# A change to a kernel

A Trainium2 kernel in raw Bass. Each change is traced through the code before it is run; then its result is given, and at the end why.

## The inputs

From the reference program:

~~~python
kernel_name = 'mk_sandwich_d2_jaxref_r8_be8f3e'
~~~

The reference program's inputs, by name, type and shape:

~~~text
L0_attn_x: float32 [4, 1024, 128]
L0_attn_Wqkv: float32 [384, 128]
L0_attn_Wout: float32 [128, 128]
L0_ffn_w_ln1: float32 [128]
L0_ffn_Wq: float32 [128, 1024]
L0_ffn_Wkva: float32 [128, 48]
L0_ffn_Wkvb: float32 [16, 512]
L0_ffn_Wo: float32 [1024, 128]
L0_ffn_w_ln2: float32 [128]
L0_ffn_Wgate: float32 [128, 8]
L0_ffn_expert_bias: float32 [8]
L0_ffn_Wg: float32 [8, 128, 64]
L0_ffn_Wu: float32 [8, 128, 64]
L0_ffn_Wd: float32 [8, 64, 128]
L0_ffn_sWg: float32 [1, 128, 64]
L0_ffn_sWu: float32 [1, 128, 64]
L0_ffn_sWd: float32 [1, 64, 128]
L1_attn_w_qkv: float32 [128, 384]
L1_ffn_U1: float32 [128, 32]
L1_ffn_V1: float32 [32, 512]
L1_ffn_b1: float32 [512]
L1_ffn_U2: float32 [512, 32]
L1_ffn_V2: float32 [32, 128]
L1_ffn_b2: float32 [128]
~~~

## The kernel

This version passes the check below. Parts that the changes do not touch are left out, as marked.

~~~python
from contextlib import ExitStack
import concourse.bass as bass
from concourse import mybir
import numpy as np
P = 128
F32 = mybir.dt.float32
BF16 = mybir.dt.bfloat16
ALU = mybir.AluOpType
ACT = mybir.ActivationFunctionType
AX_X = mybir.AxisListType.X
BATCH, T, C = 4, 1024, 128
TOK = BATCH * T
# ... lines 13 to 15 left out
HALVES = T // CH
KB = T // P
HEADS, QUAD = 16, 4
NQ = HEADS // QUAD
# ... lines 20 to 22 left out
UNITS = ROWS_P * QUAD
VW = 32
EPS = 1e-5
BASE = 1
# ... lines 27 to 29 left out
LAT, ROPE, MD = 16, 32, 48
EXPERTS, TOPK, INNER = 8, 2, 64
PAIRS = EXPERTS // 2
# ... lines 33 to 66 left out
def build(nc, ins, consts, out):
    stack = ExitStack()
    with stack:
# ... lines 70 to 72 left out
        def sem(name):
            phase_sems.append(nc.alloc_semaphore(name=name))
            nc.sync.sem_inc(phase_sems[-1], BASE)
            return phase_sems[-1]
        def end_phase():
            nc.clear_and_free_semaphores(phase_sems)
            phase_sems.clear()
# ... lines 80 to 82 left out
        def wait_alone(eng, semaphore, value, *others):
            pairs = [(x, v + BASE if isinstance(v, int) else eng.to_reg(v + BASE))
                     for x, v in ((semaphore, value), *others)]
            eng.wait_ge(semaphore, BASE + 1)
            for x, v in pairs:
                eng.wait_ge(x, v)
        q8_d = scratch("q8_d", [ITEMS, 2, 3, 8, 2, T], BF16)
        k8_d = scratch("k8_d", [ITEMS, 2, 3, 8, 2, T], BF16)
        v8_d = scratch("v8_d", [TOK, HEADS * VW])
        qm_d = scratch("qm_d", [ITEMS, 3, MD, QUAD, T], BF16)
        km_d = scratch("km_d", [BATCH, 3, MD, T], BF16)
        vm_d = scratch("vm_d", [TOK, VW])
        mx_d = scratch("mx_d", [ITEMS, 3, QUAD, T], BF16)
        o_d = scratch("o_d", [ITEMS, P, T])
# ... lines 97 to 106 left out
        wabs = sb("wabs", [C, NQ // 2, 2, LAT, QUAD])
        wout_m = sb("wout_m", [P, 2, C])
        ps = stack.enter_context(nc.psum_tensor("ps", [P, 8, UNIT], F32))
        pmax = sb("pmax", [P, QUAD, KB, 2])
        mx_sb = sb("mx_sb", [P, 2, QUAD * KB])
        m_parts = sb("m_parts", [QUAD * KB, 2, 3, P], BF16)
        m_rest = sb("m_rest", [QUAD * KB, P])
        o_sb = sb("o_sb", [P, 1, T])
        kterm_d = [scratch(f"kterm{c}_d", [BATCH, 2 * MD, T], BF16) for c in range(3)]
        ctx = dict(nc=nc, sb=sb, sem=sem, ps=ps, stack=stack)
        NB = 4
        q_buf = sb("q_buf", [P, NB, 3 * QUAD * T], BF16)
        k_buf = sb("k_buf", [P, NB, 3 * T], BF16)
        v_buf = sb("v_buf", [P, NB, KB * QUAD * VW])
        pr_buf = sb("pr_buf", [P, 12, UNIT])
        area = q_buf[:, :, :].rearrange("p a b -> p (a b)").bitcast(F32)
# ... lines 123 to 143 left out
        with nc.Block() as block:
# ... lines 145 to 164 left out
            def _(pe):
                pe.wait_ge(ld_w, 16 * (1 + len(w_sb)) + BASE)
                for h in range(HEADS):
                    mm = nc.tensor.matmul(ps[:, 0, h * LAT:(h + 1) * LAT], w_sb["wq_nope"][:, h, :],
                                          w_sb["wkvb_z"][:, h, (h % 8) * LAT:(h % 8 + 1) * LAT],
                                          start=True, stop=True)
                mm.then_inc(fold_mm, 1)
                for half in range(2):
                    for h in range(8):
                        hh = 8 * half + h
                        mm = nc.tensor.matmul(ps[:, 1 + half, 0:C], w_sb["wkvb_z"][:, hh, :],
                                              w_sb["wo_nope"][:, hh, :], start=(h == 0), stop=(h == 7))
                mm.then_inc(fold_mm, 1)
            @block.vector
            def _(dve):
                dve.wait_ge(fold_mm, 1 + BASE)
                for half in range(2):
                    for qd in range(2):
                        nc.vector.tensor_copy(
                            wabs[:, half, qd, :, :],
                            ps[:, 0, (half * 8 + qd * 4) * LAT:(half * 8 + qd * 4 + 4) * LAT]
                            .rearrange("p (h r) -> p r h", h=QUAD))
# ... lines 187 to 257 left out
        def project_heads8(name, wq, wk, wv):
# ... lines 259 to 276 left out
            with nc.Block() as block:
# ... lines 278 to 301 left out
                    with pool.Fori(0, BATCH) as b:
                        for u in range(2):
                            norm.inverse(pool, b, u)
                        for u in range(2):
                            for s in range(2):
                                pool.wait_ge(s_p2, 4 * b + 2 * u + s + 1 + BASE)
                                nc.gpsimd.tensor_tensor(parts[:, u, s, 2, :], rest[:, u, s, :], parts[:, u, s, 1, :],
                                                        ALU.subtract).then_inc(s_p3, 1)
                @block.tensor
                def _(pe):
                    with pe.Fori(0, BATCH) as b:
                        for u in range(2):
                            pe.wait_ge(norm.s_out, 2 * b + u + 1 + BASE)
                            pe.wait_ge(s_xT, 2 * b + BASE)
                            transpose_chunk(u, xn[:, u, :, :]).then_inc(s_T, 1)
                        for u in range(2):
                            pe.wait_ge(s_xT, 2 * b + u + 1 + BASE)
                            pe.wait_ge(s_r1, 4 * b + BASE)
                            for s, w in enumerate((wq, wk)):
                                nc.tensor.matmul(ps[:, 2 + 2 * s + u, :], w, xnT[:, u, :], start=True, stop=True)\
                                    .then_inc(s_qk, 1)
                            pe.wait_ge(s_vp, 2 * b + BASE)
                            for t in range(CT):
                                mm = nc.tensor.matmul(ps[:, 6 + u, t * P:(t + 1) * P], xnT[:, u, t * P:(t + 1) * P],
                                                      wv, start=True, stop=True)
                            mm.then_inc(s_v, 1)
                @block.scalar
                def _(act):
                    with act.Fori(0, BATCH) as b:
                        for u in range(2):
                            act.wait_ge(s_T, 2 * b + u + 1 + BASE)
                            act.wait_ge(s_v, 2 * b + BASE)
                            nc.scalar.activation(xnT[:, u, :], ps[:, u, :], ACT.Copy).then_inc(s_xT, 1)
                        for u in range(2):
                            act.wait_ge(s_st[u], 16 * 7 * b + BASE)
                            for s in range(2):
                                act.wait_ge(s_qk, 4 * b + 2 * u + s + 1 + BASE)
                                nc.scalar.activation(parts[:, u, s, 0, :], ps[:, 2 + 2 * s + u, :], ACT.Copy)\
                                    .then_inc(s_p1, 1)
                            for s in range(2):
                                act.wait_ge(s_r1, 4 * b + 2 * u + s + 1 + BASE)
                                nc.scalar.activation(parts[:, u, s, 1, :], rest[:, u, s, :], ACT.Copy)\
                                    .then_inc(s_p2, 1)
                @block.sync
                def _(sp):
                    sp.wait_ge(s_pad, 2 + BASE)
                    with sp.Fori(0, BATCH) as b:
                        for u in range(2):
                            sp.wait_ge(s_vp, 2 * b + u + 1 + BASE)
                            sp.dma_start(
                                v8_d[bass.ds(b * T + u * CH, CH), :].rearrange("(t p) w -> p t w", p=P),
                                v_pad[:, u, :, :, :].rearrange("p t h w -> p t (h w)")).then_inc(s_st[u], 16)
                            sp.wait_ge(s_p3, 4 * b + 2 * u + 2 + BASE)
                            for s, d in enumerate((q8_d, k8_d)):
                                for part in range(3):
                                    sp.dma_start(
                                        d[bass.ds(b * NQ, NQ), :, part, :, :, u * CH:(u + 1) * CH]
                                        .rearrange("n a d h t -> n a (d h) t"),
                                        parts[:, u, s, part, :]).then_inc(s_st[u], 16)
                    for u in range(2):
                        sp.wait_ge(s_st[u], 16 * 7 * BATCH + BASE)
        def attention(name, scale, latent, has_max, clip):
            S_BANKS, M_BANKS = 3, 2
# ... lines 365 to 371 stand in the diff
                vs = v_buf[:, :, 0:KB * VW].rearrange("p n (k w) -> p n k w", k=KB)
            else:
                vs = v_buf[:, :, :].rearrange("p n (k w) -> p n k w", k=KB)
            nm = name
            s_ld = [sem(f"{nm}_ld{s}") for s in range(NB)]
            s_mrow = [sem(f"{nm}_mrow{s}") for s in range(NB)]
            s_s = sem(nm + "_s")
            s_e = sem(nm + "_e")
            s_clip = sem(nm + "_clip")
            s_sel = sem(nm + "_sel")
            s_pv = sem(nm + "_pv")
            s_oc = sem(nm + "_oc")
            s_ost = sem(nm + "_ost")
            s_m = sem(nm + "_m")
            s_mr = sem(nm + "_mr")
            s_pm = sem(nm + "_pm")
            s_mT = sem(nm + "_mT")
            s_m1 = sem(nm + "_m1")
            s_m2 = sem(nm + "_m2")
            s_m3 = sem(nm + "_m3")
# ... lines 392 to 399 stand in the diff
            DIAGS = diags_before[-1]
            def m_events(n, t, last):
                k = t + LEAD
                off, k = 1 + k // UNITS, k % UNITS
                if last is not None and last + off >= ITEMS:
                    return []
                return [(off, k)]
            def slot(i, off=0):
                return (i + off) % NB
            def uses(b, i, off=0):
                return b + (i + off) // NB + 1
            def run_items(eng, item, first=None):
                if first is not None:
                    first()
                with eng.Fori(0, BATCH - 1) as b:
                    for i in range(NQ):
                        item(b, i, None)
                for i in range(NQ):
                    item(BATCH - 1, i, (BATCH - 1) * NQ + i)
            with nc.Block() as block:
                @block.sync
                def _(sp):
                    def load(b, i, off):
                        s = slot(i, off)
                        n = b * NQ + i + off
                        if latent:
                            for c in range(3):
                                for hf in range(2):
                                    t = 2 * c + hf
                                    sp.dma_start(qs[48 * hf:48 * hf + MD, s, c, :, :],
                                                 qm_d[bass.ds(n, 1), QTERM[t], :, :, :]
                                                 .rearrange("n r h t -> (n r) h t")).then_inc(s_ld[s], 16)
                            seq = b + (i + off) // NQ
                            for c in range(3):
                                sp.dma_start(ks[0:2 * MD, s, c, :],
                                             kterm_d[c][bass.ds(seq, 1), :, :]
                                             .rearrange("n r t -> (n r) t")).then_inc(s_ld[s], 16)
                            sp.dma_start(vs[:, s, :, :],
                                         vm_d[bass.ds(seq * T, T), :].rearrange("(k p) w -> p k w", p=P))\
                                .then_inc(s_ld[s], 16)
                        else:
                            seq = b + (i + off) // NQ
# ... lines 442 to 448 stand in the diff
                                    sp.dma_start(
# ... lines 450 to 455 stand in the diff
                    def maxima(b, i, off):
                        n = b * NQ + i + off
                        s = slot(i, off)
                        sp.wait_ge(s_m4, n + 1 + BASE)
                        sp.dma_start(mx_d[bass.ds(n, 1), :, :, :].rearrange("n c h (k q) -> (n h k) c q", q=P),
                                     m_parts[:, (i + off) % 2, :, :]).then_inc(s_mst, 16)
                        sp.wait_ge(s_mst, 16 * (n + 1) + BASE)
                        if latent:
                            for c in range(3):
                                sp.dma_start(qs[96:97, s, c, :, :], mx_d[bass.ds(n, 1), c, :, :])\
# ... lines 466 to 485 stand in the diff
                        n = b * NQ + i
                        if last is None or last + 2 < ITEMS:
                            sp.wait_ge(s_s, UNITS * n + BASE)
                            load(b, i, 2)
                        if has_max and (last is None or last + 1 < ITEMS):
                            maxima(b, i, 1)
                        sp.wait_ge(s_oc, n + 1 + BASE)
                        sp.dma_start(o_d[bass.ds(n, 1), :, :].rearrange("n p t -> (n p) t"), o_sb[:, 0, :])\
                            .then_inc(s_ost, 16)
                    run_items(sp, item, first)
                    sp.wait_ge(s_ost, 16 * ITEMS + BASE)
                @block.tensor
                def _(pe):
                    def score_unit(b, i, t):
                        g, j = divmod(t, QUAD)
                        n = b * NQ + i
                        bank = s_bank0 + t % S_BANKS
                        s = slot(i)
                        pe.wait_ge(s_e, UNITS * n + t + 1 + BASE)
                        for k, q0, nq, off in S_UNITS[g]:
                            o = ps[:, bank, off * P:(off + nq) * P]
                            if latent:
                                for c in range(3):
                                    mm = nc.tensor.matmul(o, ks[0:97, s, c, k * P:(k + 1) * P],
# ... lines 510 to 519 stand in the diff
                        n = b * NQ + i + off
                        s = slot(i, off)
                        if k == 0:
                            pe.wait_ge(s_ld[s], 16 * n_loads * uses(b, i, off) + BASE)
                        pe.wait_ge(s_mr, UNITS * n + k + 1 + BASE)
                        bank = m_bank0 + k % M_BANKS
                        for q, k0, nk, o_, _ in M_UNITS[g]:
                            o = ps[:, bank, o_ * P:(o_ + nk) * P]
                            has_diag = k0 + nk - 1 == q
                            if latent:
                                mm = nc.tensor.matmul(o, qs[0:96, s, 0, j, q * P:(q + 1) * P],
# ... lines 531 to 541 stand in the diff
                                                      skip_group_check=True)
                        mm.then_inc(s_m, 1)
                    def turn_maxima(b, i, off):
                        n = b * NQ + i + off
                        pe.wait_ge(s_pm, n + 1 + BASE)
                        pe.wait_ge(s_m4, n + BASE)
                        nc.tensor.transpose(ps[0:32, t_bank, 0:P], mx_sb[:, (i + off) % 2, :], identity[:, :])\
                            .then_inc(s_mT, 1)
                    def value_row(b, i, g):
                        n = b * NQ + i
                        s = slot(i)
                        pe.wait_ge(s_e, UNITS * n + QUAD * (g + 1) + S_BANKS + BASE)
                        if clip:
                            pe.wait_ge(s_clip, UNITS * n + QUAD * (g + 1) + BASE)
                        pe.wait_ge(s_sel, DIAGS * n + diags_before[g + 1] + BASE)
                        if g == 0:
                            pe.wait_ge(s_oc, n + BASE)
                        for k, q0, nq, off in S_UNITS[g]:
                            for bank, lo, hi in ((0, 0, 4), (1, 4, 8)):
                                a, z = max(q0, lo), min(q0 + nq, hi)
                                if a >= z:
                                    continue
                                for j in range(QUAD):
                                    v = vs[:, s, k, 0:VW] if latent else vs[:, s, k, j * VW:(j + 1) * VW]
                                    mm = nc.tensor.matmul(
                                        ps[VW * j:VW * (j + 1), o_bank + bank, (a - lo) * P:(z - lo) * P], v,
                                        pr_buf[:, (g % PRING) * QUAD + j, (off + a - q0) * P:(off + z - q0) * P],
                                        start=(k == 0), stop=(k == hi - 1), tile_position=(0, VW * j),
                                        skip_group_check=True)
                        mm.then_inc(s_pv, 1)
# ... lines 572 to 584 stand in the diff
                        s = slot(i)
                        if has_max:
                            pe.wait_ge(s_mrow[s], 16 * (3 if latent else 2) * uses(b, i) + BASE)
                        pe.wait_ge(s_ld[s], 16 * n_loads * uses(b, i) + BASE)
                        for t in range(UNITS):
                            score_unit(b, i, t)
                            if has_max:
                                for off, k in m_events(None, t, last):
                                    max_unit(b, i, off, k)
                                if t == UNITS - LEAD + 1 and (last is None or last + 1 < ITEMS):
                                    turn_maxima(b, i, 1)
                            if t % QUAD == QUAD - 1 and t >= QUAD:
                                value_row(b, i, t // QUAD - 1)
                        value_row(b, i, ROWS_P - 1)
                    run_items(pe, item, first)
                @block.scalar
                def _(act):
                    def item(b, i, last):
                        n = b * NQ + i
                        for t in range(UNITS):
                            g, j = divmod(t, QUAD)
                            act.wait_ge(s_s, UNITS * n + t + 1 + BASE)
                            if j == 0:
                                act.wait_ge(s_pv, ROWS_P * n + g + 1 + BASE)
                            nc.scalar.activation(pr_buf[:, (g % PRING) * QUAD + j, :],
                                                 ps[:, s_bank0 + t % S_BANKS, :], ACT.Exp, scale=scale)\
                                .then_inc(s_e, 1)
                    run_items(act, item, lambda: act.sem_inc(s_e, S_BANKS))
                @block.gpsimd
                def _(pool):
                    def item(b, i, last):
                        n = b * NQ + i
                        for t in range(UNITS):
                            g, j = divmod(t, QUAD)
                            for k, q0, nq, off in diag[g]:
                                if clip:
                                    wait_alone(pool, s_clip, UNITS * n + t + 1)
                                else:
                                    wait_alone(pool, s_e, UNITS * n + t + 1 + S_BANKS)
                                blk = pr_buf[:, (g % PRING) * QUAD + j, off * P:(off + 1) * P]
                                nc.gpsimd.affine_select(out=blk, in_=blk, compare_op=ALU.is_ge, fill=0.0, base=0,
# ... lines 626 to 631 stand in the diff
                    def reduce_unit(b, i, off, k):
                        j, g = divmod(k, ROWS_P)
                        n = b * NQ + i + off
                        dve.wait_ge(s_m, UNITS * n + k + 1 + BASE)
                        if k == 0:
                            dve.wait_ge(s_pm, n + BASE)
                        bank = m_bank0 + k % M_BANKS
                        for q, k0, nk, o_, part in M_UNITS[g]:
                            r = nc.vector.tensor_reduce(pmax[:, j, q, part:part + 1],
                                                        ps[:, bank, o_ * P:(o_ + nk) * P], AX_X, ALU.max)
                        r.then_inc(s_mr, 1)
                        if k == UNITS - 1:
                            dve.wait_ge(s_mr, UNITS * (n + 1) + M_BANKS + BASE)
                            dve.wait_ge(s_mT, n + BASE)
                            nc.vector.tensor_reduce(mx_sb[:, (i + off) % 2, :],
                                                    pmax[:, :, :, :].rearrange("p j q a -> p (j q) a"),
                                                    AX_X, ALU.max).then_inc(s_pm, 1)
                    def split_maxima(b, i, off):
                        n = b * NQ + i + off
                        mp = m_parts[:, (i + off) % 2, :, :]
                        dve.wait_ge(s_mT, n + 1 + BASE)
                        dve.wait_ge(s_mst, 16 * n + BASE)
                        src = ps[0:32, t_bank, 0:P]
                        nc.vector.tensor_copy(mp[:, 0, :], src).then_inc(s_m1, 1)
                        dve.wait_ge(s_m1, n + 1 + BASE)
                        nc.vector.tensor_tensor(m_rest[:, :], src, mp[:, 0, :], ALU.subtract).then_inc(s_m2, 1)
                        dve.wait_ge(s_m2, n + 1 + BASE)
                        nc.vector.tensor_copy(mp[:, 1, :], m_rest[:, :]).then_inc(s_m3, 1)
                        dve.wait_ge(s_m3, n + 1 + BASE)
# ... lines 661 to 666 stand in the diff
                            if latent:
                                nc.vector.memset(ks[96:97, :, :, :], -1.0).then_inc(s_one, 1)
                            dve.wait_ge(s_pi, 1 + BASE)
                            for k in range(UNITS):
                                reduce_unit(0, 0, 0, k)
                            split_maxima(0, 0, 0)
                            for k in range(LEAD):
                                reduce_unit(0, 0, 1, k)
                    def item(b, i, last):
                        n = b * NQ + i
                        for t in range(UNITS):
                            g, j = divmod(t, QUAD)
                            if clip:
                                dve.wait_ge(s_e, UNITS * n + t + 1 + S_BANKS + BASE)
                                p = pr_buf[:, (g % PRING) * QUAD + j, :]
                                nc.vector.tensor_scalar(p, p, float(np.exp(-10.0)), float(np.exp(10.0)),
                                                        ALU.max, ALU.min).then_inc(s_clip, 1)
                            if has_max:
                                for off, k in m_events(None, t, last):
                                    reduce_unit(b, i, off, k)
                                if t == UNITS - LEAD + 1 and (last is None or last + 1 < ITEMS):
                                    split_maxima(b, i, 1)
                        dve.wait_ge(s_pv, ROWS_P * (n + 1) + PRING + BASE)
                        dve.wait_ge(s_ost, 16 * n + BASE)
                        nc.vector.tensor_copy(o_sb[:, 0, :].rearrange("p (a t) -> p a t", a=2),
                                              ps[:, o_bank:o_bank + 2, :]).then_inc(s_oc, 1)
                    run_items(dve, item, first)
        def finish_heads8(name, wo):
            area_at[0] = 0
            norm = Norm(name + "ln")
            oT = work(2, NQ, CH)
            rden = work(2, CT, HEADS)
            on = work(2, CT, C)
            onT = work(2, CH)
            y = work(2, CT, C)
            s_ld = [sem(f"{name}_ld{u}") for u in range(2)]
            s_T = sem(name + "_T")
            s_rd = sem(name + "_rd")
            s_on = sem(name + "_on")
            s_T2 = sem(name + "_T2")
            s_c2 = sem(name + "_c2")
            s_y = sem(name + "_y")
            s_yc = sem(name + "_yc")
            s_res = sem(name + "_res")
            s_nr = sem(name + "_nr")
            with nc.Block() as block:
                @block.sync
                def _(sp):
                    with sp.Fori(0, BATCH) as b:
                        for u in range(2):
                            sp.wait_ge(s_T, 4 * 2 * b + BASE)
                            sp.dma_start(oT[:, u, :, :],
                                         o_d[bass.ds(b * NQ, NQ), :, u * CH:(u + 1) * CH]
                                         .rearrange("n p t -> p n t")).then_inc(s_ld[u], 16)
                @block.tensor
                def _(pe):
                    pe.sem_inc(s_rd, 0) if False else None
                    with pe.Fori(0, BATCH) as b:
                        for u in range(2):
                            pe.wait_ge(s_ld[u], 16 * (b + 1) + BASE)
                            for t in range(CT):
                                pe.wait_ge(s_on, 8 * b + 4 * u + t + 1 + BASE)
# ... lines 729 to 792 left out
        def project_latent():
# ... lines 794 to 807 left out
            table = {n: work(T, parts=consts[n].shape[0]) for n in TABLES}
# ... lines 809 to 836 left out
            def third_part(dve, b, u, j):
                n, r, rows, rot = job(b, u, j)
                dve.wait_ge(s_p2, n + 1 + BASE)
                s = slot4(u, j)
                nc.vector.tensor_tensor(parts[0:rows, s, 2, :], rest[0:rows, r, :], parts[0:rows, s, 1, :],
                                        ALU.subtract).then_inc(s_p3, 1)
            with nc.Block() as block:
                @block.vector
                def _(dve):
# ... lines 846 to 850 left out
                    with dve.Fori(0, BATCH) as b:
# ... lines 852 to 857 left out
                        for u in range(2):
# ... lines 859 to 863 left out
                            for j in range(JOBS):
                                n, r, rows, rot = job(b, u, j)
                                dve.wait_ge(s_mm, n + 1 + BASE)
                                dve.wait_ge(s_val, n + BASE)
                                if rot:
                                    cs, sn = tab[j == 6]
                                    nc.vector.tensor_tensor(t_cos[0:rows, r, :], ps[0:rows, 4 + 2 * r, :],
                                                            table[cs][:, u * CH:(u + 1) * CH], ALU.mult)
                                    nc.vector.tensor_tensor(t_sin[0:rows, r, :], ps[0:rows, 5 + 2 * r, :],
# ... lines 873 to 881 left out
                def _(pool):
                    pool.sem_inc(rms.s_go, 1)
                    with pool.Fori(0, BATCH) as b:
# ... lines 885 to 888 left out
                        for u in range(2):
                            for j in range(JOBS):
                                n, r, rows, rot = job(b, u, j)
                                pool.wait_ge(s_r1, n + BASE)
                                wait_alone(pool, s_cs, n + 1 + 2)
                                if rot:
                                    nc.gpsimd.tensor_tensor(val[0:rows, r, :], t_cos[0:rows, r, :],
                                                            t_sin[0:rows, r, :], ALU.add).then_inc(s_val, 1)
# ... lines 897 to 900 left out
                                nc.gpsimd.tensor_tensor(rest[0:rows, r, :], val[0:rows, r, :],
                                                        parts[0:rows, slot4(u, j), 0, :], ALU.subtract)\
                                    .then_inc(s_r1, 1)
                @block.tensor
                def _(pe):
                    with pe.Fori(0, BATCH) as b:
# ... lines 907 to 910 left out
                        for u in range(2):
# ... lines 912 to 918 left out
                            for j in range(JOBS):
                                n, r, rows, rot = job(b, u, j)
# ... lines 921 to 927 left out
                                i = nc.tensor.matmul(ps[0:rows, 4 + 2 * r, :], wa, xrT[:, u, :], start=True, stop=True)
                                if rot:
                                    i = nc.tensor.matmul(ps[0:rows, 5 + 2 * r, :], wb, xrT[:, u, :],
# ... lines 931 to 933 left out
                def _(act):
                    with act.Fori(0, BATCH) as b:
# ... lines 936 to 945 left out
                        for u in range(2):
                            for j in range(JOBS):
                                n, r, rows, rot = job(b, u, j)
# ... lines 949 to 951 left out
                                nc.scalar.activation(parts[0:rows, s, 0, :], val[0:rows, r, :], ACT.Copy)\
                                    .then_inc(s_p1, 1)
                                act.wait_ge(s_r1, n + 1 + BASE)
                                nc.scalar.activation(parts[0:rows, s, 1, :], rest[0:rows, r, :], ACT.Copy)\
                                    .then_inc(s_p2, 1)
                @block.sync
                def _(sp):
# ... lines 959 to 962 left out
                    with sp.Fori(0, BATCH) as b:
                        for u in range(2):
                            sp.wait_ge(norm.s_out, 2 * b + u + 1 + BASE)
                            sp.dma_start(xx_d[bass.ds(b * T + u * CH, CH), :].rearrange("(t p) c -> p t c", p=P),
                                         xx[:, u, :, :]).then_inc(s_xst[u], 16)
                        for u in range(2):
                            sp.wait_ge(s_vp, 2 * b + u + 1 + BASE)
                            sp.dma_start(vm_d[bass.ds(b * T + u * CH, CH), :].rearrange("(t p) w -> p t w", p=P),
                                         v_pad[:, u, :, :]).then_inc(s_vst[u], 16)
                            tok = slice(u * CH, (u + 1) * CH)
                            for j in range(JOBS):
                                n, r, rows, rot = job(b, u, j)
# ... lines 975 to 997 left out
        def finish_latent():
# ... lines 999 to 1006 left out
            s_ld = [sem(f"{name}_ld{u}") for u in range(2)]
# ... lines 1008 to 1014 left out
            with nc.Block() as block:
                @block.sync
                def _(sp):
                    with sp.Fori(0, BATCH) as b:
                        for u in range(2):
                            sp.wait_ge(s_T, 8 * b + BASE)
                            sp.dma_start(oT[:, u, :, :],
                                         o_d[bass.ds(b * NQ, NQ), :, u * CH:(u + 1) * CH]
                                         .rearrange("n p t -> p n t")).then_inc(s_ld[u], 16)
                            sp.wait_ge(s_x2, 2 * b + BASE)
                            sp.dma_start(xx[:, u, :, :],
                                         xx_d[bass.ds(b * T + u * CH, CH), :].rearrange("(t p) c -> p t c", p=P))\
                                .then_inc(s_xx[u], 16)
                @block.tensor
                def _(pe):
                    with pe.Fori(0, BATCH) as b:
                        for u in range(2):
                            pe.wait_ge(s_ld[u], 16 * (b + 1) + BASE)
# ... lines 1033 to 1038 left out
                        for u in range(2):
                            pe.wait_ge(s_on, 8 * b + 4 * u + 4 + 2 + BASE)
                            pe.wait_ge(s_c2, 4 * b + BASE)
                            for half in range(2):
                                for t in range(CT):
                                    i = nc.tensor.transpose(ps[:, 2 + 2 * u + half, t * P:(t + 1) * P],
                                                            on[:, u, t, half * P:(half + 1) * P], identity[:, :])
                                i.then_inc(s_T2, 1)
                        for u in range(2):
                            pe.wait_ge(s_c2, 4 * b + 2 * u + 2 + BASE)
                            pe.wait_ge(s_x2, 2 * b + BASE)
                            for t in range(CT):
                                for half in range(2):
                                    i = nc.tensor.matmul(ps[:, 6 + u, t * P:(t + 1) * P],
                                                         onT[:, u, half, t * P:(t + 1) * P], wout_m[:, half, :],
                                                         start=(half == 0), stop=(half == 1))
                            i.then_inc(s_y, 1)
                @block.scalar
                def _(act):
                    with act.Fori(0, BATCH) as b:
                        for u in range(2):
                            for half in range(2):
                                act.wait_ge(s_T2, 4 * b + 2 * u + half + 1 + BASE)
                                act.wait_ge(s_y, 2 * b + BASE)
                                nc.scalar.activation(onT[:, u, half, :], ps[:, 2 + 2 * u + half, :], ACT.Copy)\
# ... lines 1064 to 1085 left out
        def experts():
# ... lines 1087 to 1120 left out
            with nc.Block() as block:
                @block.scalar
                def _(act):
                    with act.Fori(0, BATCH) as b:
# ... lines 1125 to 1140 left out
                        for u in range(2):
                            for j in range(GP):
                                n = 2 * GP * b + GP * u + j
                                rows = P if j < PAIRS else INNER
                                act.wait_ge(s_gu, n + 1 + BASE)
                                act.wait_ge(s_h, n + 1 + BASE)
                                nc.scalar.activation(silu[0:rows, (GP * u + j) % 2, :],
                                                     ps[0:rows, 2 + (GP * u + j) % 2, :], ACT.Silu).then_inc(s_si, 1)
# ... lines 1149 to 1157 left out
                def _(pe):
                    with pe.Fori(0, BATCH) as b:
# ... lines 1160 to 1178 left out
                        for u in range(2):
                            pe.wait_ge(s_cc, 2 * b + u + 1 + BASE)
                            for j in range(GP):
                                n = 2 * GP * b + GP * u + j
                                rows = P if j < PAIRS else INNER
                                r = (GP * u + j) % 2
                                pe.wait_ge(s_h, n + 1 + BASE)
                                nc.tensor.matmul(ps[0:rows, 2 + r, :], w_sb["wg"][:, j * P:j * P + rows],
                                                 xrT[:, u, :], start=True, stop=True)
                                nc.tensor.matmul(ps[0:rows, 4 + r, :], w_sb["wu"][:, j * P:j * P + rows],
# ... lines 1189 to 1193 left out
                        for u in range(2):
                            pe.wait_ge(s_hc, PAIRS * (2 * b + u + 1) + BASE)
                            pe.wait_ge(s_h, GP * (2 * b + u + 1) + 2 + BASE)
                            for t in range(CT):
                                for j in range(GP):
                                    rows = P if j < PAIRS else INNER
                                    i = nc.tensor.matmul(ps[:, 6 + u, t * P:(t + 1) * P],
                                                         hT[0:rows, u, j, t * P:(t + 1) * P],
                                                         w_sb["wd"][0:rows, j, :], start=(j == 0), stop=(j == GP - 1))
                            i.then_inc(s_z, 1)
                @block.vector
                def _(dve):
                    dve.sem_inc(s_h, 2)
                    def gate(b, u):
# ... lines 1208 to 1212 left out
                        pr = prob[:, u, :, :]
# ... lines 1214 to 1216 left out
                        step(nc.vector.tensor_tensor(
                            pr, ps[:, 6 + u, 0:CT * EXPERTS].rearrange("p (t e) -> p t e", t=CT),
                            w_sb["bias"][:, :].unsqueeze(1).to_broadcast(shape), ALU.add))
                        step(nc.vector.tensor_reduce(red[:, u, :], pr, AX_X, ALU.max))
                        nc.vector.tensor_tensor(pr, pr, red[:, u, :].unsqueeze(2).to_broadcast(shape), ALU.subtract)\
# ... lines 1222 to 1224 left out
                        step(nc.vector.tensor_reduce(red[:, u, :], pr, AX_X, ALU.add))
                        step(nc.vector.reciprocal(red[:, u, :], red[:, u, :]))
                        step(nc.vector.tensor_tensor(pr, pr, red[:, u, :].unsqueeze(2).to_broadcast(shape), ALU.mult))
                        other = pr.unsqueeze(2).to_broadcast(big)
                        own = pr.unsqueeze(3).to_broadcast(big)
# ... lines 1230 to 1238 left out
                        step(nc.vector.scalar_tensor_tensor(out=comb[:, u, :, :], in0=rank[:, u, :, :],
                                                            scalar=TOPK - 0.5, in1=pr, op0=ALU.is_lt, op1=ALU.mult))
# ... lines 1241 to 1247 left out
                    with dve.Fori(0, BATCH) as b:
# ... lines 1249 to 1251 left out
                        for u in range(2):
                            dve.wait_ge(s_z, 2 * b + BASE)
                            for j in range(GP):
                                n = 2 * GP * b + GP * u + j
                                rows = P if j < PAIRS else INNER
                                r = (GP * u + j) % 2
                                dve.wait_ge(s_si, n + 1 + BASE)
                                nc.vector.tensor_tensor(hT[0:rows, u, j, :], ps[0:rows, 4 + r, :],
                                                        silu[0:rows, r, :], ALU.mult).then_inc(s_h, 1)
# ... lines 1261 to 1402 left out
        attention("a0", 8.0 ** -0.5, latent=False, has_max=False, clip=True)
# ... lines 1404 to 1408 left out
        attention("am", 0.125, latent=True, has_max=True, clip=False)
# ... lines 1410 to 1416 left out
        attention("a1", 8.0 ** -0.5, latent=False, has_max=True, clip=False)
# ... lines 1418 to 1422 left out
def lay_out(inputs):
# ... lines 1424 to 1426 left out
    w0, w1 = a["L0_attn_Wqkv"].T, a["L1_attn_w_qkv"]
    c = {
        "wq0": w0[:, 0:C][:, order], "wk0": w0[:, C:2 * C][:, order], "wv0": w0[:, 2 * C:],
        "wq1": w1[:, 0:C][:, order], "wk1": w1[:, C:2 * C][:, order], "wv1": w1[:, 2 * C:],
        "wout0": a["L0_attn_Wout"].T,
# ... lines 1432 to 1434 left out
    rope = wq[:, :, 32:].reshape(C, NQ, QUAD, 32).transpose(0, 1, 3, 2)
# ... lines 1436 to 1442 left out
    for h in range(HEADS):
        z[:, h, (h % 8) * LAT:(h % 8 + 1) * LAT] = wkvb[:, h].T
# ... lines 1445 to 1457 left out
    c["b1"] = a["L1_ffn_b1"].reshape(DFF // P, P).T
    c["b2"] = np.broadcast_to(a["L1_ffn_b2"], (P, C))
    ang = np.outer(np.arange(T, dtype=f), f(1.0) / f(100000.0) ** (np.arange(0, 32, 2, dtype=f) / f(32))).T
    cos, sin = np.repeat(np.cos(ang), 2, 0), np.repeat(np.sin(ang), 2, 0)
    sin[0::2] = -sin[0::2]
    c["cos_q"], c["sin_q"] = np.repeat(cos, QUAD, 0), np.repeat(sin, QUAD, 0)
    c["cos_k"] = np.concatenate([np.ones((LAT, T), f), cos])
    c["sin_k"] = np.concatenate([np.zeros((LAT, T), f), sin])
# ... lines 1466 to 1469 left out
def kernel(**inputs):
# ... lines 1471 to 1479 left out
    out = nc.dram_tensor("out", (BATCH, T, C), F32, kind="ExternalOutput").ap()
    build(nc, {"x": x}, consts, out)
    return run(nc, [arrays], core_ids=[0]).results[0]["out"]
~~~

## The check

Each version is built for the chip and then run in the instruction-level simulator with its race detector on. The run must end, and the outputs must be finite and agree with the reference within bounds. A version can fail by a data race, a semaphore race, a deadlock, NaN or inf, wrong values, a read of memory that it has not written, or a refusal by the build. The simulator fills memory that was never written with NaN and refuses most reads of bytes that still belong to an earlier tile. The race detector takes semaphore waits and drains, with what follows from them, as order. Queue order serves between TensorE's matmuls and transposes, except in the row-tile case below; on another engine it does not order a compute instruction's write after an earlier compute instruction's read, whatever the distance. It also counts as data races, when nothing orders them, two engines on one PSUM bank and 32-partition quadrant, reads included; two matmuls from different row tiles of one tiling mode into one bank and quadrant; and two Pool instructions in which different Q7 cores both read or both write the same 16 partitions, the cores being counted from each operand's start partition. A wait on an engine's compute instruction covers its earlier compute instructions. Most reads of SBUF or PSUM bytes last written under another tensor's name are refused, padding included.

## Change 1, to the kernel above

~~~diff
--- before.py
+++ after.py
@@ -365,7 +365,7 @@
             LEAD = 4
             o_bank, s_bank0, m_bank0, t_bank = 0, 2, 5, 7
             PRING = 3
-            n_loads = (6 + 3 + 1) if latent else (2 * (6 + 3) + 1)
+            n_loads = (6 + 3 + 1) if latent else (2 * (6 + 3 + has_max) + 1)
             qs = q_buf[:, :, :].rearrange("p n (c h t) -> p n c h t", c=3, h=QUAD)
             ks = k_buf[:, :, :].rearrange("p n (c t) -> p n c t", c=3)
             if latent:
@@ -392,8 +392,12 @@
             s_m4 = sem(nm + "_m4")
             s_mst = sem(nm + "_mst")
             s_one = sem(nm + "_one")
-            s_oneld = sem(nm + "_oneld")
+            s_oneld = [sem(nm + f"_oneld{h}") for h in range(2)]
             s_pi = sem(nm + "_pi")
+            s_clear = [sem(nm + f"_clear{e}") for e in range(2)]
+            def clear(eng, slots, done):
+                for s in slots:
+                    eng.memset(q_buf[:, s, 0:6 * T].bitcast(F32), 0.0).then_inc(done, 1)
             minus_one = o_sb[0:3, 0, :].bitcast(BF16)
             diag = [[s for s in unit if s[0] == s[1]] for unit in S_UNITS]
             diags_before = [sum(QUAD * len(d) for d in diag[:g]) for g in range(ROWS_P + 1)]
@@ -442,7 +446,7 @@
                             quad = (i + off) % NQ
                             for pr in range(2):
                                 for t in range(6):
-                                    sp.dma_start(qs[64 * pr + 8 * t:64 * pr + 8 * t + 8, s, 0, 0:2, :],
+                                    sp.dma_start(qs[64 * pr + 8 * t:64 * pr + 8 * t + 8, s, 0, pr:QUAD:2, :],
                                                  q8_d[bass.ds(n, 1), pr, QTERM[t], :, :, :]
                                                  .rearrange("n d h t -> (n d) h t")).then_inc(s_ld[s], 16)
                                 for t0, cnt in ((0, 3), (3, 2), (5, 1)):
@@ -450,6 +454,11 @@
                                         qs[64 * pr + 8 * t0:64 * pr + 8 * (t0 + cnt), s, 1, 0:2, :],
                                         k8_d[bass.ds(n, 1), pr, 0:cnt, :, :, :]
                                         .rearrange("n c d h t -> (n c d) h t")).then_inc(s_ld[s], 16)
+                            if has_max:
+                                for pr in range(2):
+                                    sp.dma_start(qs[64 * pr + 48:64 * pr + 51, s, 0, pr:QUAD:2, :],
+                                                 qs[51:54, s, 0, pr:QUAD:2, :])\
+                                        .then_inc(s_ld[s], 16)
                             sp.dma_start(vs[:, s, :, :],
                                          v8_d[bass.ds(seq * T, T), quad * QUAD * VW:(quad + 1) * QUAD * VW]
                                          .rearrange("(k p) w -> p k w", p=P)).then_inc(s_ld[s], 16)
@@ -466,20 +475,28 @@
                                     .then_inc(s_mrow[s], 16)
                         else:
                             for pr in range(2):
-                                sp.dma_start(qs[64 * pr + 48:64 * pr + 51, s, 0, 0:2, :],
+                                sp.dma_start(qs[64 * pr + 48:64 * pr + 51, s, 0, pr:QUAD:2, :],
                                              mx_d[bass.ds(n, 1), :, :, :]
                                              .rearrange("n c (a r) t -> (n c) a r t", r=2)[:, :, pr, :])\
                                     .then_inc(s_mrow[s], 16)
+                    def take_off_rows(half):
+                        for s in (2 * half, 2 * half + 1):
+                            for pr in range(2):
+                                sp.dma_start(qs[64 * pr + 48:64 * pr + 51, s, 1, 0:2, :],
+                                             minus_one.rearrange("p (a t) -> p a t", a=2))\
+                                    .then_inc(s_oneld[half], 16)
                     def first():
+                        if not latent:
+                            sp.wait_ge(s_clear[0], 2 + BASE)
+                        load(0, 0, 0)
+                        load(0, 0, 1)
                         if has_max and not latent:
                             sp.wait_ge(s_one, 1 + BASE)
-                            for s in range(NB):
-                                for pr in range(2):
-                                    sp.dma_start(qs[64 * pr + 48:64 * pr + 51, s, 1, 0:2, :],
-                                                 minus_one.rearrange("p (a t) -> p a t", a=2))\
-                                        .then_inc(s_oneld, 16)
-                        load(0, 0, 0)
-                        load(0, 0, 1)
+                            take_off_rows(0)
+                        if not latent:
+                            sp.wait_ge(s_clear[1], 2 + BASE)
+                        if has_max and not latent:
+                            take_off_rows(1)
                         if has_max:
                             maxima(0, 0, 0)
                     def item(b, i, last):
@@ -510,10 +527,9 @@
                                                           qs[0:97, s, c, j, q0 * P:(q0 + nq) * P],
                                                           start=(c == 0), stop=(c == 2))
                             else:
-                                r0, rows = 64 * (j % 2), (51 if has_max else 48)
-                                mm = nc.tensor.matmul(o, qs[r0:r0 + rows, s, 1, j // 2, k * P:(k + 1) * P],
-                                                      qs[r0:r0 + rows, s, 0, j // 2, q0 * P:(q0 + nq) * P],
-                                                      start=True, stop=True, tile_position=(r0, 0))
+                                mm = nc.tensor.matmul(o, qs[:, s, 1, j // 2, k * P:(k + 1) * P],
+                                                      qs[:, s, 0, j, q0 * P:(q0 + nq) * P],
+                                                      start=True, stop=True)
                         mm.then_inc(s_s, 1)
                     def max_unit(b, i, off, k):
                         j, g = divmod(k, ROWS_P)
@@ -531,11 +547,9 @@
                                                       ks[0:96, s, 0, k0 * P:(k0 + nk) * P],
                                                       start=True, stop=not has_diag, skip_group_check=True)
                             else:
-                                r0 = 64 * (j % 2)
-                                mm = nc.tensor.matmul(o, qs[r0:r0 + 48, s, 0, j // 2, q * P:(q + 1) * P],
-                                                      qs[r0:r0 + 48, s, 1, j // 2, k0 * P:(k0 + nk) * P],
-                                                      start=True, stop=not has_diag, tile_position=(r0, 0),
-                                                      skip_group_check=True)
+                                mm = nc.tensor.matmul(o, qs[:, s, 0, j, q * P:(q + 1) * P],
+                                                      qs[:, s, 1, j // 2, k0 * P:(k0 + nk) * P],
+                                                      start=True, stop=not has_diag, skip_group_check=True)
                             if has_diag:
                                 mm = nc.tensor.matmul(ps[:, bank, (o_ + nk - 1) * P:(o_ + nk) * P],
                                                       ident_bf[:, :], causal_bf[:, :], start=False, stop=True,
@@ -572,13 +586,15 @@
                     def first():
                         pe.sem_inc(s_pv, PRING)
                         if has_max:
+                            if not latent:
+                                pe.wait_ge(s_oneld[0], 16 * 4 + BASE)
                             for k in range(UNITS):
                                 max_unit(0, 0, 0, k)
                             turn_maxima(0, 0, 0)
                             for k in range(LEAD):
                                 max_unit(0, 0, 1, k)
                             if not latent:
-                                pe.wait_ge(s_oneld, 16 * 2 * NB + BASE)
+                                pe.wait_ge(s_oneld[1], 16 * 4 + BASE)
                             else:
                                 pe.wait_ge(s_one, 1 + BASE)
                     def item(b, i, last):
@@ -626,6 +642,8 @@
                                                         pattern=[[1, P]], channel_multiplier=-1).then_inc(s_sel, 1)
                     if has_max and not latent:
                         nc.gpsimd.memset(minus_one, -1.0).then_inc(s_one, 1)
+                    if not latent:
+                        clear(pool, (2, 3), s_clear[1])
                     run_items(pool, item)
                 @block.vector
                 def _(dve):
@@ -661,6 +679,8 @@
                         nc.vector.tensor_tensor(mp[:, 2, :], m_rest[:, :], mp[:, 1, :], ALU.subtract)\
                             .then_inc(s_m4, 1)
                     def first():
+                        if not latent:
+                            clear(dve, (0, 1), s_clear[0])
                         if has_max:
                             dve.sem_inc(s_mr, M_BANKS)
                             nc.vector.memset(pmax[:, :, :, :], -3.0e38).then_inc(s_pi, 1)
~~~

### Trace

1. The diff, in order.
- `n_loads` becomes `2 * (6 + 3 + has_max) + 1` for the non-latent case.
- `s_oneld` becomes two semaphores. `s_clear` is a pair, and `clear` zeroes `q_buf[:, s, 0:6 * T]`.
- Query loads go to columns `pr:QUAD:2`.
- With `has_max`, two SBUF-to-SBUF copies put rows 51:54 into rows 48:51 and 112:115.
- The maxima row load uses the same columns. `take_off_rows(half)` replaces the loop over NB, and `first()` on SP is reordered.
- Score and max matmuls use all 128 partitions, with query column j and key column j // 2, and no `tile_position`.
- PE waits on `s_oneld[0]` and `s_oneld[1]`. Pool clears slots 2 and 3, DVE clears slots 0 and 1.

2. Extent of the clear. `qs` views a slot as (c h t) with c=3, h=4, T=1024. Queries at c=0, h 0..3 occupy elements 0..4095. Keys at c=1, h 0:2 occupy 4096..6143. `0:6 * T` is 0..6143, exactly both. As F32 it is 3072 words. The slot offset is 12288·s bf16 elements, which is even, and the row of 49152 is even, so the bitcast is aligned. All 128 partitions are written, so the newly read rows 48..63 and 112..127 have a writer under the name `q_buf`.

3. Do the full contractions give the right numbers? Head j has pr = j % 2, a = j // 2. The source `q8_d[n, pr, term, :, :, :]` has its h axis equal to a, and destination `pr:QUAD:2` sends a to column pr + 2a = j.
- For j=1: column 1 holds data in rows 64..111 and zeros in rows 0..47.
- Key column 0 holds head 0 in rows 0..47 and head 1 in rows 64..111. The product for rows 0..47 is 0 times finite, so only head 1 remains.
- For j=2: column 2, rows 0..47, key column 1.
- For j=3: column 3, rows 64..111, key column 1.
No later load touches the opposite half of a column. The sums match those of the old row tiles.

4. Extra rows in scores. For a0, key rows 48:64 and 112:128 stay zero. For a1, keys hold -1 in 48:51 and 112:115. The maxima row load has source `(a r)` with r=pr, giving column pr + 2a, so the maxima of head j land in column j, in its own half. In column 1, rows 48:51 remain zero from the clear and rows 112:115 hold the maxima. Each head subtracts its own maximum once.

5. Extra rows in the max matmuls. These now read query rows 48:51 times -1. Could stale maxima from the slot's prior item leak in? `load` copies `qs[51:54, s, 0, pr:QUAD:2, :]` over them. Rows 51:54 lie above the 48 query rows and the 3 maxima rows and are never written after the clear, so they are zero. For pr=1 columns 1 and 3 go to 112:115. Source and destination are disjoint. The leak is removed before each use.

6. Load counts. With `has_max`: 12 query + 6 key + 2 zero + 1 value = 21 = 2·10+1. Without: 19. PE waits `16 * n_loads * uses`: 336 for use 1, 1344 for use 4, plus BASE. Every increment of a use is required, and the next use of a slot is issued only after PE has passed the earlier wait.

7. Slot reuse. At item n SP waits `s_s >= UNITS * n + BASE`, then loads n+2 into the slot of n-2. For n=2: 64 score units, so items 0 and 1 are complete and slot 0 is free. PE waited `s_mrow` of item 0 before those scores, so the old maxima DMA precedes the zero copy. For n=13, the last load, slot 15 % 4 = 3 was used by item 11, finished. For n=14 the condition stops it.

8. Does the maxima DMA overwrite rows while max matmuls or the zero copy still touch them? `maxima` waits `s_m4 >= n + 1`. That increment follows `s_mT`, `s_pm`, the reductions of all 32 units and their `s_m` waits; PE waited `s_ld` at k == 0. So the zero copy and all max reads come before the new rows. Lead units at t=28..31 belong to item n+2, another slot.

9. First trips. DVE issues two memsets, each +1 on `s_clear[0]`. SP waits 2 + BASE, the whole count, then loads slots 0 and 1. PE sees the cleared bytes through DVE, `s_clear`, the SP DMA, then `s_ld`. Pool does the same for slots 2 and 3 through `s_clear[1]`, waited on SP before any `load(.., 2)` at item 0. In a0 this wait is also present, since its condition is `not latent`.

10. Minus-one rows. Per half there are 2 slots × 2 pr = 4 DMAs, 64. PE waits `16 * 4 + BASE` on `s_oneld[0]` before units of items 0 and 1 (slots 0, 1), and on `s_oneld[1]` before the main loop, whose first max unit at off 2 uses slot 2. `take_off_rows(0)` follows the `s_clear[0]` wait and `take_off_rows(1)` follows `s_clear[1]`, so no clear overwrites them. They write rows 48:51 and 112:115 of c=1; the key loads write other rows. Could DVE overwrite `minus_one` in `o_sb` early? Its copy waits `s_pv` of item 0, after both PE waits.

11. Is there a cycle at the start? DVE clears before waiting. Pool does the `minus_one` memset and its clears before items. SP waits only on those, then issues loads and rows. PE proceeds through `s_oneld[0]`, `s_ld[0]`, `s_mr`; DVE reduces; `s_m4` frees SP's `maxima(0, 0, 0)`. PE's `s_oneld[1]` wait depends on SP work issued before that. No cycle exists. The latent phase skips clears and unused semaphores keep their base, needing no wait.

12. Engine and PSUM legality. Both memsets target SBUF from partition 0, so each Pool core keeps its own partitions. The score and max banks are unchanged. Removing row tiles leaves the causal add and the scores in the same row tile, and the Trainium skill states that matmuls start and complete in program order. `value_row` keeps its column tiles with full K. Contraction 128 and N at most 512 are legal. SBUF gains nothing; three more semaphores per attention are small against the 256 on the core, of which some are reserved.

13. Weighing. The riskiest new access is the max matmul's read of query rows 48:51 in a reused slot. It is closed by the zero copy counted in `n_loads` and the `s_m4` wait before new maxima. A residual doubt is whether the builder accepts `bitcast(F32)` on the sliced slot, though sizes and offsets divide evenly. The forecast is a pass.

Verdict before the run: it passes the check (chance of passing: 88 in 100).

### Result

The version passed the check.

## Why change 1 passed

A near version failed with a data race:

~~~text
RaceCondition: Single-core race (core 0)
WRITE(q_buf) without proper synchronization with prior op READ(q_buf) which is PE instruction #8617, but this WRITE is only synchronized with PE instructions through #8608. The current op is SDMA packets on HWDGE queue of SP (qSPDynamicHW) engines 0,1,2 (#980 on engine 0).
Prior Instruction I-17063 :  PE Matmult out=[dt.float32@ps_set+2944:[[4096, 128], [1, 128]]] in=[dt.bfloat16@q_buf_set+4096:[[49152, 128], [1, 128]], dt.bfloat16@q_buf_set:[[49152, 128], [1, 128]]] start_tensor_calc=True stop_tensor_calc=False tile_size=(128, 128) tile_position=(0, 0) 
[cut]
~~~

From that version to this one (the hunks that bear on the fault; one other is left out):

~~~diff
--- before.py
+++ after.py
@@ -393,5 +393,5 @@
             s_mst = sem(nm + "_mst")
             s_one = sem(nm + "_one")
-            s_oneld = sem(nm + "_oneld")
+            s_oneld = [sem(nm + f"_oneld{h}") for h in range(2)]
             s_pi = sem(nm + "_pi")
             s_clear = [sem(nm + f"_clear{e}") for e in range(2)]
@@ -480,4 +480,10 @@
                                              .rearrange("n c (a r) t -> (n c) a r t", r=2)[:, :, pr, :])\
                                     .then_inc(s_mrow[s], 16)
+                    def take_off_rows(half):
+                        for s in (2 * half, 2 * half + 1):
+                            for pr in range(2):
+                                sp.dma_start(qs[64 * pr + 48:64 * pr + 51, s, 1, 0:2, :],
+                                             minus_one.rearrange("p (a t) -> p a t", a=2))\
+                                    .then_inc(s_oneld[half], 16)
                     def first():
                         if not latent:
@@ -485,13 +491,11 @@
                         load(0, 0, 0)
                         load(0, 0, 1)
+                        if has_max and not latent:
+                            sp.wait_ge(s_one, 1 + BASE)
+                            take_off_rows(0)
                         if not latent:
                             sp.wait_ge(s_clear[1], 2 + BASE)
                         if has_max and not latent:
-                            sp.wait_ge(s_one, 1 + BASE)
-                            for s in range(NB):
-                                for pr in range(2):
-                                    sp.dma_start(qs[64 * pr + 48:64 * pr + 51, s, 1, 0:2, :],
-                                                 minus_one.rearrange("p (a t) -> p a t", a=2))\
-                                        .then_inc(s_oneld, 16)
+                            take_off_rows(1)
                         if has_max:
                             maxima(0, 0, 0)
@@ -583,4 +587,6 @@
                         pe.sem_inc(s_pv, PRING)
                         if has_max:
+                            if not latent:
+                                pe.wait_ge(s_oneld[0], 16 * 4 + BASE)
                             for k in range(UNITS):
                                 max_unit(0, 0, 0, k)
@@ -589,5 +595,5 @@
                                 max_unit(0, 0, 1, k)
                             if not latent:
-                                pe.wait_ge(s_oneld, 16 * 2 * NB + BASE)
+                                pe.wait_ge(s_oneld[1], 16 * 4 + BASE)
                             else:
                                 pe.wait_ge(s_one, 1 + BASE)
~~~

The max matmuls now read key operand `qs[:, s, 1, j // 2, ...]` over all 128 partitions, so they cover rows 48:51 and 112:115, which `take_off_rows` fills by DMA. The old 48-row operands did not. The most fragile place is therefore the start of PE's `first()`. The line `pe.wait_ge(s_oneld[0], 16 * 4 + BASE)` now stands before the first `max_unit`. It requires all four DMAs into slots 0 and 1 to finish. `s_oneld[1]` does the same for slots 2 and 3 before the main loop.

The near version issued all eight row DMAs on one `s_oneld`, and PE waited for it only after the initial maxima. Its message shows PE reading `q_buf_set+4096`, the key column 0 of slot 0, over 128 partitions, with `stop_tensor_calc=False`. The output `ps_set+2944` is bank 5, a maxima bank. The write names `q_buf` on SDMA engines 0,1,2, which fits a three-row transfer. The message does not print its destination, but it is likely a minus-one DMA into slot 0. SP had no wait covering that PE read: #8617 against #8608.

The deciding rule is the checker's: a DMA's write needs order, from semaphore waits and drains, against a compute engine's earlier read of the same bytes. The DMA page likewise makes the full completion increment the sign that data has landed.

On a chip. No chip run of this version is shown, and a pass in the simulator leaves that open.

The trace in hindsight. The forecast was right. Step 10 decided it: four DMAs, 64 increments, awaited before the reads of slots 0 and 1. Step 13 ranked the stale query rows as riskier; the near run failed on an access that step 10 covers.

Step 7 is false in "64 score units", and step 8 in "all 32 units" and "t=28..31". The causal triangle has 8 · 9 / 2 = 36 blocks and a 512-column unit holds at most four, so there are at least 9 units per head and 36 per item. The wait at n=2 is at least 72, and the last four t values start no earlier than 32. `ROWS_P` itself is left out. The ordering conclusions survive.

The pass settles step 13's doubt about `bitcast(F32)`.

To carry over. When a matmul operand is widened to all partitions, list every DMA that writes the added rows and check that each widened read either follows a wait for its full completion or is itself waited for before the DMA is issued, start-up reads included.
